# A change to a kernel

A Trainium2 kernel in raw Bass. Each change is traced through the code before it is run; then its result is given, and at the end why.

## The inputs

From the reference program:

~~~python
kernel_name = 'mk_vit_tower_d4_tok_img1024_r4_341d21'
~~~

The reference program's inputs, by name, type and shape:

~~~text
x: float32 [16, 3, 96, 96]
L0_tok_ln1_w: float32 [768]
L0_tok_ln1_b: float32 [768]
L0_tok_lin_w: float32 [768, 256]
L0_tok_lin_b: float32 [256]
L0_tok_ln2_w: float32 [256]
L0_tok_ln2_b: float32 [256]
L0_tok_pos_embedding: float32 [1, 37, 256]
L0_tok_cls_token: float32 [1, 1, 256]
L0_attn_qkv_w: float32 [768, 256]
L0_attn_qkv_b: float32 [768]
L0_attn_proj_w: float32 [256, 256]
L0_attn_proj_b: float32 [256]
L0_attn_rel_pos_emb: float32 [511, 256]
L0_ffn_Ws: float32 [256, 8]
L0_ffn_bs: float32 [8]
L0_ffn_Wg: float32 [8, 256, 688]
L0_ffn_Wu: float32 [8, 256, 688]
L0_ffn_Wd: float32 [8, 688, 256]
L1_attn_Wq: float32 [256, 256]
L1_attn_Wk: float32 [256, 256]
L1_attn_Wv: float32 [256, 256]
L1_attn_Wo: float32 [256, 256]
L1_attn_lq1: float32 [8]
L1_attn_lk1: float32 [8]
L1_attn_lq2: float32 [8]
L1_attn_lk2: float32 [8]
L1_attn_rms_w: float32 [16]
L1_ffn_gate_w: float32 [16, 256]
L1_ffn_expert_bias: float32 [16]
L1_ffn_w1: float32 [16, 256, 256]
L1_ffn_w2: float32 [16, 256, 256]
L1_ffn_w3: float32 [16, 256, 256]
L1_ffn_sw1: float32 [256, 256]
L1_ffn_sw2: float32 [256, 256]
L1_ffn_sw3: float32 [256, 256]
L2_attn_Wq: float32 [256, 1024]
L2_attn_Wk: float32 [256, 1024]
L2_attn_Wv: float32 [256, 1024]
L2_attn_Wo: float32 [1024, 256]
L2_attn_null_k: float32 [1, 16, 1, 64]
L2_attn_null_v: float32 [1, 16, 1, 64]
L2_attn_logit_scale: float32 [16]
L2_ffn_router_weight: float32 [64, 256]
L2_ffn_expert_bias: float32 [64]
L2_ffn_w1: float32 [64, 256, 128]
L2_ffn_w2: float32 [64, 128, 256]
L2_ffn_sw1: float32 [512, 256]
L2_ffn_sw2: float32 [256, 512]
L3_attn_Wq: float32 [256, 256]
L3_attn_Wv: float32 [256, 256]
L3_attn_Wo: float32 [256, 256]
L3_attn_Wg: float32 [256, 256]
L3_attn_beta: float32 [16]
L3_attn_ln_gamma: float32 [256]
L3_attn_ln_beta: float32 [256]
L3_ffn_gate_w: float32 [256, 16]
L3_ffn_gate_b: float32 [16]
L3_ffn_w1: float32 [16, 256, 352]
L3_ffn_b1: float32 [16, 352]
L3_ffn_w3: float32 [16, 256, 352]
L3_ffn_b3: float32 [16, 352]
L3_ffn_w2: float32 [16, 352, 256]
L3_ffn_b2: float32 [16, 256]
L3_ffn_sw1: float32 [256, 704]
L3_ffn_sb1: float32 [704]
L3_ffn_sw3: float32 [256, 704]
L3_ffn_sb3: float32 [704]
L3_ffn_sw2: float32 [704, 256]
L3_ffn_sb2: float32 [256]
~~~

## The kernel

This version passes the check below. Parts that the changes do not touch are left out, as marked.

~~~python
from contextlib import ExitStack
import numpy as np
import concourse.bass as bass
from concourse import mybir
ALU = mybir.AluOpType
ACT = mybir.ActivationFunctionType
AX = mybir.AxisListType
F32 = mybir.dt.float32
F32R = mybir.dt.float32r
BF16 = mybir.dt.bfloat16
P = 128
B, T, D = 16, 37, 256
N = B * T
HN = N // 2
# ... lines 15 to 17 left out
HP = PB // 2
PD = 768
PK = PD // P
KD = D // P
H = 16
OFFSETS = 2 * T - 1
# ... lines 24 to 31 left out
class AttentionPlan:
    def __init__(self, dv, keys, subs, before):
        self.dv, self.keys, self.subs = dv, keys, subs
        self.chunks = H * dv // P
# ... lines 36 to 39 left out
        self.steps = [(p, i) for p in range(B // 2) for i in range(subs)]
        self.group = B // 8 if subs == 2 else 1
        self.groups = B // 2 // self.group
        self.turn_at = [(g + 1) * self.group * subs - 1 for g in range(self.groups - 1)]
        self.out_lag = 2 if subs == 2 else 1
        self.at = sum(len(a.steps) for a in before)
        self.groups_at = sum(a.groups for a in before)
# ... lines 47 to 57 left out
        self.chunks = self.whole + self.tails
# ... lines 59 to 74 left out
        self.at = sum(2 * m.chunks for m in before)
# ... lines 76 to 85 left out
class NormPlan:
    def __init__(self, n, src, out, after, cols=N, kc=KD, ones="mean_d", w=None):
        self.n, self.src, self.out, self.after, self.cols = n, src, out, after, cols
# ... lines 89 to 95 left out
    at, out = 0, {}
# ... lines 97 to 108 left out
WEIGHTS_LO, WEIGHTS_LO_W = packed([("lin", PK * D), ("qkv0", KD * 3 * D), ("o0", KD * D),
# ... lines 110 to 112 left out
def vit_tower(nc, ins, out, last_stage=99):
    ctx = ExitStack()
    with ctx:
        sems = {}
        def sem(name):
            if name not in sems:
                sems[name] = ctx.enter_context(nc.semaphore(name))
            return sems[name]
        def sb(name, shape):
            return ctx.enter_context(nc.sbuf_tensor(name, shape, F32))
        def over(name, shape, at, base=None):
# ... lines 124 to 129 left out
        ps = ctx.enter_context(nc.psum_tensor("ps", [P, 8, BANK], F32))
# ... lines 131 to 185 left out
        att_w = {0: (region(WEIGHTS_LO, "qkv0", KD), region(WEIGHTS_LO, "o0", KD)),
# ... lines 187 to 199 left out
        mixed = arena[:, 0:KD * N].rearrange("p (k n) -> p k n", k=KD)
# ... lines 201 to 205 left out
        q_all = q_raw[:, :].rearrange("p (m n) -> p m n", m=8)
# ... lines 207 to 251 left out
        for l in range(4):
            norms.append(NormPlan(f"att{l}", h, xn, ("h_embed", 1) if l == 0 else (f"h_moe{l - 1}", 4)))
            if l == 3:
                norms.append(NormPlan("ema", mixed, normed3, ("mixed", 1), w="gamma"))
            norms.append(NormPlan(f"moe{l}", h, xn, (f"h_att{l}", 4)))
        for at, s in enumerate(norms):
# ... lines 258 to 264 left out
        def _(sp):
# ... lines 266 to 276 left out
            for l, m in enumerate(MOE):
# ... lines 278 to 303 left out
                def stream(c, place, i):
# ... lines 305 to 307 left out
                    if l == 2 and place == m.peeled - 1:
                        sp.wait_ge(sem("out_proj"), 4 * (l + 1))
# ... lines 310 to 325 left out
        def _(pe):
            def keep_busy(bank, n):
                busy = consts[:, 0:2 * P].bitcast(BF16)
                for _ in range(n):
                    pe.matmul(ps[:, bank, 0:BANK], busy[:, 0:P], busy, start=True, stop=True)
            def norm(s, free=3):
                means(s)
                if free is not None:
                    keep_busy(free, 4)
                variances(s, free)
            def means(s):
                for t in range(2):
                    pe.wait_ge(sem(s.after[0]), s.after[1] if s.src is not h else max(1, s.after[1] * (t + 1) // 2))
                    for k in range(s.kc):
                        mm = pe.matmul(ps[:, 4 + t, 0:s.hc], const(s.ones), s.src[:, k, t * s.hc:(t + 1) * s.hc],
                                       start=(k == 0), stop=(k == s.kc - 1))
                    mm.then_inc(sem("mean"), 1)
            def variances(s, free):
                for t, rows in s.tiles:
                    if s.kc_sq == s.kc and t in (0, 2):
                        pe.wait_ge(sem("square"), s.at + (1 if t == 0 else 2))
                    for k in range(s.kc_sq):
                        mm = pe.matmul(ps[0:rows, 6, t:t + 1], s.sq[:, k, t * P:t * P + rows], const(s.ones)[:, 0:1],
                                       start=(k == 0), stop=(k == s.kc_sq - 1))
                mm.then_inc(sem("var"), 1)
                if free is not None:
                    keep_busy(free, 5)
                pe.wait_ge(sem("rstd_ready"), s.index + 1)
                for t, rows in s.tiles:
                    bank, col = (7, t * P) if t < 3 else (6, (t - 2) * P)
                    mm = pe.matmul(ps[:, bank, col:col + rows], rstd[0:rows, t:t + 1].broadcast_to([rows, P]),
                                   ident[0:rows, 0:rows], start=True, stop=True)
                    if t in (2, TT - 1):
                        mm.then_inc(sem("rstd_spread"), 1)
            def project(l, w, chunks):
                pe.wait_ge(sem(f"att_w{0 if l == 1 else l}"), 16)
                j = 0
                order = ATT[l].order if l < 3 else [divmod(n, chunks) for n in range(3 * chunks)]
                for n, (kind, m) in enumerate(order):
                    m += kind * chunks
                    for t in range(2):
# ... lines 367 to 370 left out
                        for k in range(KD):
                            cols = slice(t * HN, (t + 1) * HN)
                            if l == 2:
# ... lines 374 to 380 left out
                                mm = pe.matmul(ps[:, j % 8, 0:HN], wl, x2_hi[:, k, cols], start=False, stop=(k == KD - 1))
                                continue
                            mm = pe.matmul(ps[:, j % 8, 0:HN], w[:, k, m * P:(m + 1) * P],
                                           xn[:, k, cols], start=(k == 0), stop=(k == KD - 1))
                        mm.then_inc(sem(f"proj{l}"), 1)
                        j += 1
            def attention(l):
                a = ATT[l]
                w_qkv, w_o = att_w[l]
# ... lines 390 to 392 left out
                for par in range(2):
                    pe.wait_ge(sem(f"proj_out{l}_{par}"), 3 * a.chunks)
                keep_busy(2, 10 if l < 2 else 1)
                def score(s):
                    p, i = a.steps[s]
                    if s >= 1:
                        pe.wait_ge(sem("scored"), a.at + s)
                    for img in range(2):
                        tok = (2 * p + img) * T
                        for m in range(a.chunks):
                            head = m * a.hpc
                            dst = ps[64 * img:64 * img + 64, head // 8,
                                     (head % 8) * S:(head % 8 + a.hpc) * S]
                            mm = pe.matmul(dst, q_all[:, i * a.chunks + m, tok:tok + 64],
                                           kb[:, m, :, 2 * p + img, :], start=(head % 8 == 0),
                                           stop=(head % 8 + a.hpc == 8), skip_group_check=True)
                    mm.then_inc(sem("score"), 1)
                def stack(p, r):
                    if p * a.rounds + r >= 1:
                        pe.wait_ge(sem(f"stacked_even{l}"), p * a.rounds + r)
                        pe.wait_ge(sem(f"stacked_odd{l}"), p * a.rounds + r)
                    for n in range(4):
                        img, m = divmod(4 * r + n, a.chunks)
                        mm = pe.transpose(ps[0:S, 4, n * P:(n + 1) * P], vv[:, m, 2 * p + img, :], ident)
                    mm.then_inc(sem(f"stack{l}"), 1)
                def turn_out(g):
                    if l == 1:
                        pe.wait_ge(sem("rms_normed"), g + 1)
                    else:
                        pe.wait_ge(sem("summed"), a.at + g + 1)
                    if g:
                        pe.wait_ge(sem("out_copied"), a.groups_at + g)
                    for n in range(a.group):
                        for m in range(a.chunks):
                            dst = ps[:, out_bank[l] + n // 2 + m // 4, (2 * n % 4 + m % 4) * P:(2 * n % 4 + m % 4 + 1) * P]
                            mm = pe.transpose(dst, out_view(l, g * a.group + n)[:, m * P:(m + 1) * P], ident)
                    mm.then_inc(sem("turned"), 1)
                def turn_probs(s):
                    p, i = a.steps[s]
                    pe.wait_ge(sem("exped"), a.at + s + 1)
                    if s >= 1:
                        pe.wait_ge(sem("probs_copied"), a.at + s)
                    if l == 2 and s >= 2:
                        pe.wait_ge(sem("out_copied"), a.groups_at + s - 1)
                    for g in range(8):
                        mm = pe.transpose(ps[:, 2 + g // 4, (g % 4) * P:(g % 4 + 1) * P],
                                          probs[:, s % 2, g * P:(g + 1) * P], ident)
                    mm.then_inc(sem("probs_turned"), 1)
                def values(s, part):
                    p, i = a.steps[s]
                    if part == 0:
                        ahead = 2 if l == 0 else 1
                        if s >= ahead:
                            pe.wait_ge(sem("summed"), a.at + s - ahead + 1)
                        keep_busy(value_banks(l, s), 1 if l == 2 else 2)
                        pe.wait_ge(sem("probs_copied"), a.at + s + 1)
                        pe.wait_ge(sem(f"stacked_even{l}"), (p + 1) * a.rounds)
                        pe.wait_ge(sem(f"stacked_odd{l}"), (p + 1) * a.rounds)
                    d1 = a.dv + 1
                    each = 16 // a.parts
                    for n in range(part * each, (part + 1) * each):
                        img, g = divmod(n, 8)
                        st = stack_view(a, 2 * (p % 2) + img)
                        if l == 2:
                            bank, col = 5 + g // 3, (g % 3) * 2 * d1
                        else:
                            bank, col = value_banks(l, s), g * 2 * d1
                        at = (g * 2 + img) * T
                        mm = pe.matmul(ps[64 * img:64 * img + 64, bank, col:col + 2 * d1], probs_t[:, at:at + 64],
                                       st[:, 2 * g:2 * g + 2, :].rearrange("p h d -> p (h d)"),
                                       start=(col == 0), stop=True, skip_group_check=True)
                    if part == a.parts - 1:
                        mm.then_inc(sem("valued"), 1)
                pe.wait_ge(sem("stack_ones"), l + 1)
                score(0)
                if l == 2:
                    pe.wait_ge(sem("null_v_ready"), 1)
                for r in range(a.rounds):
                    stack(0, r)
                    keep_busy(7, 2)
# ... lines 473 to 479 stand in the diff
                        score(s + 2)
                    if stacks:
                        stack(p + 1, 1 if a.rounds > 1 else 0)
                    values(s, 0)
                    if s - a.out_lag in a.turn_at:
                        turn_out(a.turn_at.index(s - a.out_lag))
                    if a.rounds > 1:
                        if stacks:
                            stack(p + 1, 2)
# ... lines 489 to 506 stand in the diff
                if l == 0:
                    pe.wait_ge(sem("router_w_in"), 32)
                for t in range(TT):
                    for k in range(KD):
                        mm = pe.matmul(ps[:, 0, t * m.e:(t + 1) * m.e], xn[:, k, t * P:(t + 1) * P],
                                       router_w[:, k, m.col:m.col + m.e], start=(k == 0), stop=(k == KD - 1))
# ... lines 513 to 519 stand in the diff
                        mm = pe.transpose(ps[0:m.e, 2 * n + t // 4, (t % 4) * P:(t % 4 + 1) * P],
                                          src[:, t, 0:m.e], ident)
                mm.then_inc(sem("gates_turned"), 1)
            def experts(l):
                m = MOE[l]
                hid_hi, hid_lo, w_hi, w_lo = split[m.glu]
                total = 2 * m.chunks
                def bank_of(place, t):
                    return 4 + 2 * t if m.glu else 4 + 2 * (place % 2) + t
                def split_product(dst, w_at, slot, xh, xl, first, last, **kw):
                    wh, wl = w_hi[:, slot, w_at:w_at + P], w_lo[:, slot, w_at:w_at + P]
                    pe.matmul(dst, wh, xh, start=first, stop=False, **kw)
                    pe.matmul(dst, wh, xl, start=False, stop=False, **kw)
                    return pe.matmul(dst, wl, xh, start=False, stop=last, **kw)
                def up(place, i, t):
                    slot = place % RING
                    if t == 0:
                        pe.wait_ge(sem("w_lo_done"), m.chunks_at + i * RING + place + 1)
                    u = 2 * place + t
                    if m.glu and u >= 2:
                        pe.wait_ge(sem("act_done"), m.at + i * (2 * RING) + u - 1)
                        if u - 2 < 2 * m.shared_chunks:
                            pe.wait_ge(sem("hidden_done"), m.at + u - 1)
                        else:
                            pe.wait_ge(sem("gated_u"), m.at_glu + i * (2 * RING) + u - 1 - 2 * m.shared_chunks)
                    elif u >= 4:
                        pe.wait_ge(sem("act_done"), m.at + i * (2 * RING) + u - 3)
                    for n in range(2 if m.glu else 1):
                        for k in range(KD):
                            cols = slice(t * HN, (t + 1) * HN)
                            mm = split_product(ps[:, bank_of(place, t) + n, 0:HN], (n * KD + k) * P, slot,
                                               x_hi[:, k, cols], x_lo[:, k, cols], k == 0, k == KD - 1)
                    mm.then_inc(sem("up_done"), 1)
                def down(place, i, t):
                    slot = place % RING
                    hid = (2 * place + t) % m.slots
                    if 2 * place + t == 0:
                        pe.wait_ge(sem("gates_ready"), l + 1)
                    pe.wait_ge(sem("hid_lo_done"), m.at + i * (2 * RING) + 2 * place + t + 1)
                    for d in range(KD):
                        mm = split_product(ps[:, 2 * d + t, 0:HN], m.up_cols + d * P, slot, hid_hi[:, hid, :],
                                           hid_lo[:, hid, :], place == 0,
                                           2 * place + t >= total - 2, skip_group_check=True)
                    mm.then_inc(sem("down_done"), 1)
                def down_of(place, t, i):
                    u = 2 * place + t - m.lag
                    if u >= 0:
                        down(u // 2, i, u % 2)
                def body(c, place, i):
                    for t in range(2):
                        up(place, i, t)
                        if 2 * place + t == m.lag - 1:
# ... lines 572 to 578 stand in the diff
                    if m.bias and place == m.peeled - 1:
                        for d in range(KD):
                            for t in range(2):
                                pe.matmul(ps[:, 2 * d + t, 0:HN], b2[0:m.e, d * P:(d + 1) * P],
                                          gates_t[0:m.e, t * HN:(t + 1) * HN], start=False, stop=False,
                                          skip_group_check=True)
                pe.wait_ge(sem("x_split"), 2 * l + 2)
                chunk_walk(pe, m, body)
                for u in range(total - m.lag, total):
                    down(u // 2, 0, u % 2)
            pe.wait_ge(sem("consts_in"), 16)
            keep_busy(3, 12)
            s = norm_of["patch"]
            for k in range(PK):
                if k % (PK // 2) == 0:
                    pe.wait_ge(sem(f"patches_in{k // (PK // 2)}"), 16)
                for t in range(2):
                    mm = pe.matmul(ps[:, 4 + t, 0:s.hc], const(s.ones), s.src[:, k, t * s.hc:(t + 1) * s.hc],
                                   start=(k == 0), stop=(k == PK - 1))
                    if k == PK - 1:
                        mm.then_inc(sem("mean"), 1)
            pe.wait_ge(sem("rel_summed"), 1)
            for key in range(T):
                at = T - 1 - key
                mm = pe.matmul(ps[0:64, 6 + key // 32, key % 32 * H:(key % 32 + 1) * H], const("shift")[0:OFFSETS, at:at + 64],
                               rel_sums, start=True, stop=True)
            mm.then_inc(sem("rel_turned"), 1)
            pe.wait_ge(sem("lin_w_scaled"), 1)
            for t in range(2):
                pe.wait_ge(sem("centred"), t + 1)
                for m in range(KD):
                    for k in range(PK):
                        mm = pe.matmul(ps[:, 2 * m + t, 0:HP], lin_scaled[:, k, m * P:(m + 1) * P],
                                       s.cen[:, k, t * HP:(t + 1) * HP], start=(k == 0), stop=(k == PK - 1))
            mm.then_inc(sem("embedded"), 1)
            pe.wait_ge(sem("bias0_ready"), 2)
            for m in range(KD):
                for k in range(PK):
                    mm = pe.matmul(ps[:, 7, m:m + 1], lin_w[:, k, m * P:(m + 1) * P], vec("ln1_b", k),
                                   start=(k == 0), stop=(k == PK - 1))
            mm.then_inc(sem("bias_embedded"), 1)
            pe.wait_ge(sem("squares_summed"), 1)
            variances(s, 5)
            keep_busy(5, 6)
            norm(norm_of["embed"])
            keep_busy(3, 14)
            for l in range(4):
                if last_stage < 2 * l + 1:
                    break
                norm(norm_of[f"att{l}"])
                if l < 3:
                    attention(l)
                else:
                    project(3, att_w[3][0], KD)
                    pe.wait_ge(sem("proj_out3_0"), 6)
                    pe.wait_ge(sem("gate_out3"), KD)
# ... lines 635 to 641 stand in the diff
                route(l)
                experts(l)
        @block.scalar
        def _(act):
            loaded = [0]
            def load_table(func):
                if loaded[0]:
                    act.wait_ge(sem("table_loaded"), loaded[0])
                loaded[0] += 1
                act.activation(act_scratch[:, :], ident[:, 0:1], func).then_inc(sem("table_loaded"), 1)
            def norm(s, after=None):
                load_table(ACT.Sqrt)
                squares(s)
                deviations(s)
                if after is not None:
                    load_table(after)
            def squares(s):
                for t in range(2):
                    act.wait_ge(sem("centred"), s.at + t + 1)
                    cols = slice(t * s.hc, (t + 1) * s.hc)
                    act.activation(s.sq[:, :, cols], s.cen[:, :, cols], ACT.Square).then_inc(sem("square"), 1)
            def deviations(s):
                act.wait_ge(sem("var"), s.index + 1)
                rows = s.tiles[-1][1]
                act.activation(std[:, 0:TT - 1], ps[:, 6, 0:TT - 1], ACT.Sqrt, bias=eps_col)
                act.activation(std[0:rows, TT - 1:TT], ps[0:rows, 6, TT - 1:TT], ACT.Sqrt,
                               bias=eps_col[0:rows]).then_inc(sem("std"), 1)
            def from_proj(l, j):
                act.wait_ge(sem(f"proj{l}"), j + 1)
            def attention(l):
                a = ATT[l]
                S = a.keys
                if l == 0:
                    act.wait_ge(sem("sub_scaled"), 1)
                def high_weights(n):
                    kind, m = a.order[n]
                    m += kind * a.chunks
                    if n == 0:
                        act.wait_ge(sem("att_w2"), 16)
                    if n >= RING:
                        act.wait_ge(sem("proj2"), 2 * (n - RING + 1))
                    act.activation(w2_hi[:, n % RING, :].rearrange("p (k n) -> p k n", k=KD),
                                   att_w[2][0][:, :, m * P:(m + 1) * P], ACT.Copy).then_inc(sem("w2_hi_done"), 1)
                if l == 2:
                    for n in range(RING - 1):
                        high_weights(n)
                    for t in range(2):
                        cols = slice(t * HN, (t + 1) * HN)
                        act.wait_ge(sem("normed_att2"), t + 1)
                        act.activation(x2_hi[:, :, cols], xn[:, :, cols], ACT.Copy).then_inc(sem("x2_hi_done"), 1)
                for j in range(0, 6 * a.chunks, 2):
                    kind, m = a.order[j // 2]
                    if l == 2 and 1 <= j // 2 <= 3 * a.chunks - RING + 1:
                        high_weights(j // 2 + RING - 2)
                    from_proj(l, j)
                    src = ps[:, j % 8, 0:HN]
                    imgs = src.rearrange("p (b s) -> p b s", b=B // 2)
                    done = sem(f"proj_out{l}_0")
                    if kind == 0 and l == 0:
                        act.activation(q_all[:, m, 0:HN], src, ACT.Identity, bias=small[:, m:m + 1],
                                       scale=0.25).then_inc(done, 1)
                    elif kind == 0 and l == 1:
                        act.activation(q_all[:, m, 0:HN], src, ACT.Identity, scale=small[:, 8:9])
                        act.activation(q_all[:, 2 + m, 0:HN], src, ACT.Identity, scale=small[:, 9:10]).then_inc(done, 1)
                    elif kind == 0:
                        if m == 0:
                            act.wait_ge(sem("logit_scale_ready"), 1)
                        act.activation(q_all[:, m, 0:HN], src, ACT.Identity, scale=small[:, 24 + m:25 + m]).then_inc(done, 1)
                    elif kind == 1:
                        for jh in range(a.hpc):
                            bias = small[:, 48 + 8 * m + jh:49 + 8 * m + jh] if l == 0 else 0.0
                            ins_ = act.activation(kblk_view(a)[:, m, jh, 0:B // 2, 0:T], imgs, ACT.Identity, bias=bias,
                                                  scale=head_mask(a)[:, jh:jh + 1])
                        ins_.then_inc(done, 1)
                    else:
                        bias = vec("v_b", m) if l == 0 else 0.0
                        act.activation(v_view(a)[:, m, 0:B // 2, 0:T], imgs, ACT.Identity, bias=bias).then_inc(done, 1)
                def stack_even(p, rounds):
                    for r in rounds:
                        act.wait_ge(sem(f"stack{l}"), p * a.rounds + r + 1)
# ... lines 722 to 735 left out
                for s, (p, i) in enumerate(a.steps):
                    stacks = s + 1 < len(a.steps) and a.steps[s + 1][1] == 0
                    if s + 1 < len(a.steps):
# ... lines 739 to 755 left out
                if l == 1:
                    load_table(ACT.Sqrt)
                    root_mean_square(a.groups - 1)
                copy_out(l, a, a.groups - 1)
# ... lines 760 to 762 left out
            def copy_out(l, a, g):
                act.wait_ge(sem("turned"), a.groups_at + g + 1)
                for n in range(a.group):
# ... lines 766 to 770 left out
                    dst = q_all[:, 0:a.chunks, 2 * p * T:2 * (p + 1) * T].rearrange("p m (i t) -> p m i t", i=2)
                    ins_ = act.activation(dst, src, ACT.Copy, scale=small[:, 10:11] if l == 1 else 1.0)
                ins_.then_inc(sem("out_copied"), 1)
# ... lines 774 to 841 left out
            for l in range(4):
# ... lines 843 to 847 left out
                else:
                    for j in range(0, 12, 2):
                        kind, m = divmod(j // 2, KD)
                        from_proj(3, j)
                        dst = (q_all, v_flat, gate3)[kind]
# ... lines 853 to 872 left out
        def _(pool):
# ... lines 874 to 883 left out
            for l in range(4):
# ... lines 885 to 905 left out
                for s in range(len(a.steps) if a else 0):
                    S = a.keys
# ... lines 908 to 911 left out
        def _(dve):
# ... lines 913 to 917 left out
            def centre(s):
                dve.wait_ge(sem(s.after[0]), s.after[1])
                for t in range(2):
                    cols = slice(t * s.hc, (t + 1) * s.hc)
                    dve.wait_ge(sem("mean"), s.at + t + 1)
# ... lines 923 to 945 left out
            def attention(l):
                a = ATT[l]
                S = a.keys
                def low_weights(n):
# ... lines 950 to 952 left out
                    dve.tensor_tensor(w2_lo[:, n % RING, :].rearrange("p (k n) -> p k n", k=KD),
                                      att_w[2][0][:, :, m * P:(m + 1) * P],
# ... lines 955 to 966 left out
                dve.memset(q_all[:, 0:a.subs * a.chunks, N:NPAD], 0.0).then_inc(sem("q_pad"), 1)
# ... lines 968 to 973 left out
                for j in range(1, 6 * a.chunks, 2):
# ... lines 975 to 981 left out
                    if kind == 0 and l == 0:
                        dve.tensor_scalar(q_all[:, m, HN:N], src, vec("q_b", m), 0.25, ALU.add, ALU.mult).then_inc(done, 1)
                    elif kind == 0 and l == 1:
                        for i in range(2):
                            ins_ = dve.tensor_scalar(q_all[:, 2 * i + m, HN:N], src, small[:, 8 + i:9 + i], None, ALU.mult)
                        ins_.then_inc(done, 1)
                    elif kind == 0:
                        dve.tensor_scalar(q_all[:, m, HN:N], src, small[:, 24 + m:25 + m], None, ALU.mult).then_inc(done, 1)
# ... lines 990 to 1007 left out
                def scored(s):
                    dve.wait_ge(sem("score"), a.at + s + 1)
                    if s >= 2:
                        dve.wait_ge(sem("exped"), a.at + s - 1)
                    src = ps[:, 0:2, 0:8 * S].rearrange("p b (h s) -> p b h s", h=8)
                    dst = scores[:, s % 2, 0:H * S].rearrange("p (b h s) -> p b h s", b=2, h=8)
                    if l == 0:
                        bias = bias0[:, :, :].rearrange("p (b h) s -> p b h s", b=2)
                    else:
                        bias = spread(spread(const("causal37" if S == T else "causal38"), 1, 8), 1, 2)
                    dve.tensor_tensor(dst, src, bias, ALU.add).then_inc(sem("scored"), 1)
                    dve.wait_ge(sem("scored"), a.at + s + 1)
                    dve.tensor_reduce(row_max[:, s % 2, :], scores[:, s % 2, 0:H * S].rearrange("p (h s) -> p h s", h=H),
                                      AX.X, ALU.max).then_inc(sem("maxed"), 1)
                def stack_odd(p, rounds):
                    for r in rounds:
                        dve.wait_ge(sem(f"stacked_even{l}"), p * a.rounds + r + 1)
                        if p >= 2:
                            dve.wait_ge(sem("valued"), a.at + (p - 1) * a.subs)
                        src, dst = stack_parts(a, p, r, 1)
                        dve.tensor_copy(dst, src).then_inc(sem(f"stacked_odd{l}"), 1)
                def summed(s):
                    p, i = a.steps[s]
                    d1 = a.dv + 1
                    dve.wait_ge(sem("valued"), a.at + s + 1)
                    if l != 1 and s >= 1:
                        dve.wait_ge(sem("turned"), a.groups_at + s)
                    if l == 2:
                        parts = [(ps[:, 5 + b, 0:n * d1].rearrange("p (h d) -> p h d", h=n), 6 * b, n)
                                 for b, n in enumerate((6, 6, 4))]
                    else:
                        parts = [(ps[:, value_banks(l, s), 0:H * d1].rearrange("p (h d) -> p h d", h=H), 0, H)]
                    for src, h0, n in parts:
                        ins_ = dve.reciprocal(sums_r[:, i, h0:h0 + n], src[:, :, a.dv])
                    link(ins_)
                    if i == 1:
                        link(dve.tensor_scalar(sums_r[:, 1, :], sums_r[:, 1, :], small[:, 11:12], None, ALU.mult))
                    out_p = out_view(l, p)
                    dst = (att_tmp[:, :] if i == 1 else out_p).rearrange("p (h d) -> p h d", h=H)
                    for n_, (src, h0, n) in enumerate(parts):
                        ins_ = dve.tensor_tensor(dst[:, h0:h0 + n, :], src[:, :, 0:a.dv],
                                                 spread(sums_r[:, i, h0:h0 + n], 2, a.dv), ALU.mult)
                    ins_.then_inc(sem("summed"), 1)
                    if i == 1:
                        dve.wait_ge(sem("summed"), a.at + s + 1)
                        link(dve.tensor_tensor(out_p, out_p, att_tmp[:, :], ALU.subtract))
                def group_view(g):
                    return g_ring[:, :, :].rearrange("p r n -> p (r n)")[:, g * a.group * D:(g + 1) * a.group * D]
                def mean_square(g):
                    o = group_view(g)
                    sq = v_raw_free[:, 0:a.group * D]
                    link(dve.tensor_tensor(sq, o, o, ALU.mult))
                    link(dve.tensor_reduce(rms[:, :], sq.rearrange("p (h d) -> p h d", d=a.dv), AX.X, ALU.add))
                    dve.tensor_scalar(rms[:, :], rms[:, :], 1.0 / a.dv, EPS, ALU.mult, ALU.add).then_inc(sem("mean_square"), 1)
                def rms_norm(g):
                    o = group_view(g).rearrange("p (h d) -> p h d", d=a.dv)
                    dve.wait_ge(sem("rms_ready"), g + 1)
                    link(dve.reciprocal(rms[:, :], rms[:, :]))
                    dve.tensor_tensor(o, o, spread(rms[:, :], 2, a.dv), ALU.mult).then_inc(sem("rms_normed"), 1)
                scored(0)
                stack_odd(0, range(a.rounds))
                scored(1)
                for s, (p, i) in enumerate(a.steps):
                    stacks = s + 1 < len(a.steps) and a.steps[s + 1][1] == 0
                    if stacks and a.rounds > 1:
                        stack_odd(p + 1, range(1))
                    if s + 2 < len(a.steps):
                        scored(s + 2)
                    if stacks:
                        stack_odd(p + 1, range(a.rounds)[1 if a.rounds > 1 else 0:])
                    if l == 1 and s - 2 in a.turn_at:
                        rms_norm(a.turn_at.index(s - 2))
                    summed(s)
                    if l == 1 and s in a.turn_at:
                        mean_square(a.turn_at.index(s))
                if l == 1:
                    mean_square(a.groups - 1)
                    rms_norm(a.groups - 1)
            def residual(l, bias):
                for t in range(2):
# ... lines 1088 to 1094 stand in the diff
                            ins_ = dve.tensor_tensor(h[:, m, cols], src, h[:, m, cols], ALU.add)
                        ins_.then_inc(sem(f"h_att{l}"), 1)
            def ema():
                for j in range(1, 8, 2):
                    kind, m = divmod(j // 2, KD)
                    dve.wait_ge(sem("proj3"), j + 1)
                    dve.tensor_copy((q_all, v_flat)[kind][:, m, HN:N], ps[:, j % 8, 0:HN]).then_inc(sem("proj_out3_1"), 1)
                dve.wait_ge(sem("decay_ready"), 1)
                dve.wait_ge(sem("proj_out3_0"), 4)
                dve.wait_ge(sem("proj_out3_1"), 4)
                for m in range(KD):
                    link(dve.tensor_tensor_scan(state[:, m, :], decay[:, m, :], v_flat[:, m, :], 0.0, ALU.mult, ALU.add))
                dve.tensor_tensor(mixed, q_all[:, 0:KD, 0:N], state, ALU.mult).then_inc(sem("mixed"), 1)
                norm(norm_of["ema"], "normed_ema")
                dve.wait_ge(sem("normed_ema"), 2)
                dve.wait_ge(sem("proj_out3_0"), 6)
                dve.wait_ge(sem("gate_out3"), 2)
                for k in range(KD):
                    ins_ = dve.scalar_tensor_tensor(mixed[:, k, :], normed3[:, k, :], vec("ln_beta", k), gate3[:, k, :],
                                                    ALU.add, ALU.mult)
                ins_.then_inc(sem("ema_gated"), 1)
            def route(l):
                m = MOE[l]
                E, K = m.e, m.k
                raw, logit, hit, gate = (router[n] for n in ("raw", "logit", "hit", "gate"))
                src = ps[:, 0, 0:TT * E].rearrange("p (t e) -> p t e", t=TT)
                bias = spread(vec("router_b", m.col, E), 1, TT)
                if l == 2:
                    link(dve.memset(gates_t[0:E, 0:N], 0.0))
                dve.wait_ge(sem("logits"), l + 1)
                link(dve.memset(logit[:, :, E:E + 8], SENTINEL))
                if l == 2:
                    dve.wait_ge(sem("sigmoid2"), 1)
                    link(dve.tensor_tensor(logit[:, :, 0:E], raw[:, :, 0:E], bias, ALU.add))
                elif l == 1:
                    link(dve.tensor_copy(raw[:, :, 0:E], src))
                    link(dve.tensor_tensor(logit[:, :, 0:E], raw[:, :, 0:E], bias, ALU.add))
                elif l == 0:
                    link(dve.tensor_tensor(logit[:, :, 0:E], src, bias, ALU.add))
                    link(dve.tensor_copy(raw[:, :, 0:E], logit[:, :, 0:E]))
                else:
                    link(dve.tensor_tensor(raw[:, :, 0:E], src, bias, ALU.add))
                    link(dve.tensor_reduce(r_small[:, 0, :], raw[:, :, 0:E], AX.X, ALU.max))
                    dve.tensor_tensor(gate[:, :, 0:E], raw[:, :, 0:E], spread(r_small[:, 0, :], 2, E),
                                      ALU.subtract).then_inc(sem("raw_shifted3"), 1)
                    dve.wait_ge(sem("raw_exp3"), 1)
                    link(dve.tensor_reduce(r_small[:, 1, :], gate[:, :, 0:E], AX.X, ALU.add))
                    link(dve.reciprocal(r_small[:, 2, :], r_small[:, 1, :]))
                    link(dve.tensor_tensor(raw[:, :, 0:E], gate[:, :, 0:E], spread(r_small[:, 2, :], 2, E), ALU.mult))
                    link(dve.tensor_copy(logit[:, :, 0:E], raw[:, :, 0:E]))
                for t in range(TT):
                    ins_ = dve.max(top8[:, t, :], logit[:, t, 0:E])
                link(ins_)
                link(dve.memset(top8[:, :, K:8], SENTINEL))
                for t in range(TT):
                    ins_ = dve.match_replace(hit[:, t, 0:E + 8], top8[:, t, :], logit[:, t, 0:E + 8], TAKEN)
                link(ins_)
                link(dve.tensor_scalar(hit[:, :, 0:E], hit[:, :, 0:E], TAKEN, None, ALU.is_equal))
                hits = hit[:, :, 0:E]
                if l in (0, 1):
                    link(dve.tensor_scalar(gate[:, :, 0:E], hits, -MASKED, MASKED, ALU.mult, ALU.add))
                    link(dve.tensor_tensor(gate[:, :, 0:E], gate[:, :, 0:E], raw[:, :, 0:E], ALU.add))
                    link(dve.tensor_reduce(r_small[:, 0, :], gate[:, :, 0:E], AX.X, ALU.max))
                    dve.tensor_tensor(gate[:, :, 0:E], gate[:, :, 0:E], spread(r_small[:, 0, :], 2, E),
                                      ALU.subtract).then_inc(sem(f"raw_shifted{l}"), 1)
                    dve.wait_ge(sem(f"raw_exp{l}"), 1)
                elif l == 2:
                    link(dve.tensor_tensor(gate[:, :, 0:E], raw[:, :, 0:E], hits, ALU.mult))
                else:
                    dve.tensor_tensor(gate[:, :, 0:E], raw[:, :, 0:E], hits, ALU.mult).then_inc(sem("gated"), 1)
                if l != 3:
                    link(dve.tensor_reduce(r_small[:, 1, :], gate[:, :, 0:E], AX.X, ALU.add))
                    if l == 2:
                        link(dve.tensor_scalar(r_small[:, 1, :], r_small[:, 1, :], 1e-20, None, ALU.add))
                    link(dve.reciprocal(r_small[:, 2, :], r_small[:, 1, :]))
                    dve.tensor_tensor(gate[:, :, 0:E], gate[:, :, 0:E], spread(r_small[:, 2, :], 2, E),
                                      ALU.mult).then_inc(sem("gated"), 1)
            def spread_gates(l):
                E = MOE[l].e
                dve.wait_ge(sem("gates_turned"), l + 1)
# ... lines 1175 to 1354 left out
        at, w = fields[name]
# ... lines 1356 to 1372 left out
    for name, src in (("ln1_w", "L0_tok_ln1_w"), ("ln1_b", "L0_tok_ln1_b"), ("lin_b", "L0_tok_lin_b"),
                      ("ln2_w", "L0_tok_ln2_w"), ("ln2_b", "L0_tok_ln2_b"), ("proj_b", "L0_attn_proj_b"),
                      ("gamma", "L3_attn_ln_gamma"), ("ln_beta", "L3_attn_ln_beta"), ("sb2", "L3_ffn_sb2")):
# ... lines 1376 to 1445 left out
~~~

## The check

Each version is built for the chip and then run in the instruction-level simulator with its race detector on. The run must end, and the outputs must be finite and agree with the reference within bounds. A version can fail by a data race, a semaphore race, a deadlock, NaN or inf, wrong values, a read of memory that it has not written, or a refusal by the build. The simulator fills memory that was never written with NaN and refuses most reads of bytes that still belong to an earlier tile.

## Change 1, to the kernel above

~~~diff
--- before.py
+++ after.py
@@ -473,7 +473,14 @@
                 score(1)
                 for s, (p, i) in enumerate(a.steps):
                     stacks = s + 1 < len(a.steps) and a.steps[s + 1][1] == 0
+                    if s == len(a.steps) - 1:
+                        pe.wait_ge(sem("out_copied"), a.groups_at + a.groups // 2)
+                        pe.wait_ge(sem("scored"), a.at + s + 1)
+                        if l == 2:
+                            out_job(w_o, a.chunks, q_all, 0, 0)
                     turn_probs(s)
+                    if s == len(a.steps) - 1:
+                        out_job(w_o, a.chunks, q_all, 1 if l == 2 else 0, 0)
                     if stacks and a.rounds > 1:
                         stack(p + 1, 0)
                     if s + 2 < len(a.steps):
@@ -489,18 +496,19 @@
                         values(s, 1)
                         if stacks:
                             stack(p + 1, 3)
-                keep_busy(4, (6, 9, 11)[l])
+                if l < 2:
+                    out_job(w_o, a.chunks, q_all, 1, 0)
+                keep_busy(4, (2, 5, 4)[l])
                 turn_out(a.groups - 1)
-                keep_busy(4, 4)
-                output(l, w_o, a.chunks, q_all, ("out_copied", a.groups_at + a.groups))
-            def output(l, w_o, chunks, src, after):
-                pe.wait_ge(sem(after[0]), after[1])
-                for t in range(2):
-                    for m in range(KD):
-                        for k in range(chunks):
-                            mm = pe.matmul(ps[:, 4 + 2 * m + t, 0:HN], w_o[:, k, m * P:(m + 1) * P],
-                                           src[:, k, t * HN:(t + 1) * HN], start=(k == 0), stop=(k == chunks - 1))
-                        mm.then_inc(sem("out_proj"), 1)
+                keep_busy(4, 3)
+                pe.wait_ge(sem("out_copied"), a.groups_at + a.groups)
+                for m in range(KD):
+                    out_job(w_o, a.chunks, q_all, m, 1)
+            def out_job(w_o, chunks, src, m, t):
+                for k in range(chunks):
+                    mm = pe.matmul(ps[:, 4 * t + m, 0:HN], w_o[:, k, m * P:(m + 1) * P],
+                                   src[:, k, t * HN:(t + 1) * HN], start=(k == 0), stop=(k == chunks - 1))
+                mm.then_inc(sem("out_proj"), 1)
             def route(l):
                 m = MOE[l]
                 pe.wait_ge(sem(f"normed_moe{l}"), 2)
@@ -513,7 +521,7 @@
                 mm.then_inc(sem("logits"), 1)
             def turn_gates(l):
                 m = MOE[l]
-                keep_busy(3, (2, 2, 13, 2)[l])
+                keep_busy(3, 13 if l == 2 else 0)
                 pe.wait_ge(sem("gated"), l + 1)
                 for n, src in enumerate([router["gate"], router["hit"]][:2 if l == 2 else 1]):
                     for t in range(TT):
@@ -572,7 +580,7 @@
                             turn_gates(l)
                             if not m.shared_chunks:
                                 pe.wait_ge(sem("gates_ready"), l + 1)
-                                keep_busy(1, 24)
+                                keep_busy(1, 18)
                             elif not m.glu:
                                 keep_busy(7, 8)
                         down_of(place, t, i)
@@ -635,7 +643,10 @@
                     keep_busy(3, 1)
                     norm(norm_of["ema"])
                     keep_busy(3, 14)
-                    output(3, att_w[3][1], KD, mixed, ("ema_gated", 1))
+                    pe.wait_ge(sem("ema_gated"), 1)
+                    for t in range(2):
+                        for m in range(KD):
+                            out_job(att_w[3][1], KD, mixed, m, t)
                 if last_stage < 2 * l + 2:
                     break
                 norm(norm_of[f"moe{l}"])
@@ -1088,7 +1099,7 @@
                     for m in range(KD):
                         cols = slice(t * HN, (t + 1) * HN)
                         dve.wait_ge(sem("out_proj"), 4 * l + 2 * t + m + 1)
-                        src = ps[:, 4 + 2 * m + t, 0:HN]
+                        src = ps[:, 4 * t + m, 0:HN]
                         if bias:
                             ins_ = dve.scalar_tensor_tensor(h[:, m, cols], src, vec(bias, m), h[:, m, cols], ALU.add, ALU.add)
                         else:
~~~

### Trace

1. Hunks in order.
   - Attention step loop: at the last step, PE gets waits on `out_copied` and `scored`, plus `out_job` calls for t=0 around `turn_probs(s)`.
   - Attention tail: `output` is replaced by `out_job`. The bank moves from `4 + 2 * m + t` to `4 * t + m`, and the `keep_busy(4, ...)` counts shrink.
   - `turn_gates` and `body`: `keep_busy` counts change on banks 3 and 1.
   - Layer 3: `output(3, ...)` becomes a wait on `ema_gated` and four `out_job` calls.
   - DVE `residual`: the read moves to `ps[:, 4 * t + m, 0:HN]`.

2. Bank map. Old (t,m): (0,0)=4, (0,1)=6, (1,0)=5, (1,1)=7. New: (0,0)=0, (0,1)=1, (1,0)=4, (1,1)=5. The reader in `residual` uses the same new formula, so writer and reader agree. HN = 592/2 = 296 fp32 = 1184 bytes, inside one 2 KiB bank.

3. Count and order of `out_proj`. `residual` waits for `4 * l + 2 * t + m + 1`, so the order must be (0,0), (0,1), (1,0), (1,1).
   - For l=0 and l=1: m=0 after the last `turn_probs`, m=1 after the loop (`if l < 2`), then the two t=1 jobs.
   - For l=2: m=0 before `turn_probs`, m=1 after it (`1 if l == 2 else 0`), then the two t=1 jobs.
   - For l=3: the t, m loops.
   
   Each layer gives four increments in that order, all from PE. The counts close.

4. Can the new wait on `out_copied` hang?
   - l=0 has one image pair per group and eight groups, so the wait is for 4. At s=6, `turn_out(5)` already waited for `groups_at + 5`.
   - l=1 has subs=2, so group=2, groups=4, `turn_at` = [3, 7, 11] and out_lag 2. The wait is for 2, and `turn_out(2)` at s=13 already waited for `groups_at + 2`.
   - l=2 waits for 4. The printed `turn_probs(6)` already waited for `groups_at + 5`.
   
   No new block arises.

5. Does the t=0 job read finished columns of `q_all`? Copies for pairs 0 to 3 fill columns `2 * p * T` to `2 * (p+1) * T`, which ends at 8*37 = 296 = HN. Four groups of one pair, or two groups of two, cover exactly that. Later ACT copies write from column 296 up, so they are disjoint from this read.

6. Are banks 0 and 1 free at the last step? They hold scores, read by DVE in `scored(s)` through `src = ps[:, 0:2, ...]`, whose add increments `scored`. The new `pe.wait_ge(sem("scored"), a.at + s + 1)` waits for the last of those adds. The last `score` call was at s = len-3, so PE writes no more scores. The following `tensor_reduce` reads SBUF `scores`, not PSUM. DVE reaches `scored(last)` two steps earlier, before it needs anything from this PE step, so no cycle forms.

7. Are banks 4 and 5 free when the t=1 jobs write them? Bank 4 held the stack transposes. The last `values` waited for `stacked_even` and `stacked_odd`, so its ACT and DVE readers are done. Bank 5 may hold values, and `value_banks` is in left-out lines. Its reader is `summed`. The last `turn_out` waits for `summed` (for l=1, `rms_normed`, which DVE increments after its `summed` steps), and the jobs come after that. This closes for every layer.

8. Who next touches the banks the projections occupy, before `residual` has read them? After attention, PE runs `norm(norm_of[f"moe{l}"])`, which begins with `means`. It writes `ps[:, 4 + t, 0:s.hc]`, so t=0 writes bank 4 and t=1 writes bank 5. Its guard is `pe.wait_ge(sem(s.after[0]), s.after[1] if s.src is not h else max(1, s.after[1] * (t + 1) // 2))`. The plan is `NormPlan(f"moe{l}", h, xn, (f"h_att{l}", 4))`, so src is h. The wait is max(1, 4*1//2) = 2 for t=0 and 4 for t=1.

9. What does `h_att` = 2 certify? In `residual` the line `ins_.then_inc(sem(f"h_att{l}"), 1)` stands inside the m loop, so increments come after (0,0), (0,1), (1,0), (1,1). The value 2 means DVE has read (0,0) and (0,1).
   - In the old map those were banks 4 and 6, so bank 4 was free for the t=0 mean, and banks 5 and 7 were free at 4.
   - In the new map those are banks 0 and 1. Bank 4 now holds (1,0), which DVE reads only in its third add.

10. Does anything else order the two at l=0? PE: the fourth `out_proj`, end of attention, `norm(moe0)`, wait `h_att0` >= 2, then matmul `start=True` into bank 4, columns 0:hc, with hc half of N. DVE: the second add increments `h_att0` to 2, then it waits for `out_proj` >= 3, then reads `ps[:, 4, 0:HN]`. PE already met that `out_proj` wait, so both are released together. PE needs `h_att0` = 4 only for t=1. No printed wait holds the bank 4 write until the third add completes. The PSUM page of the Trainium skill states that a PE write and a VectorE read of one bank and quadrant at once raise a collision. The bytes overlap as well.

11. Is the race confined to one layer? The moe norm follows the residual in each of the four layers with the same guard, so it recurs. Bank 5 is safe, since t=1 waits for 4, after both (1,0) and (1,1).

12. Remaining hunks. `keep_busy(3, 0)` runs an empty loop. The smaller counts remove only PE filler and no waits. The layer 3 wait on `ema_gated` keeps the old value 1.

13. Weighing. The added work inside attention is guarded. The fault is the bank renumbering against the half-way wait in `means`: PE writes bank 4 while DVE has yet to read, or is reading, the (1,0) projection. It appears on the first layer with nothing to order it. Wrong values could follow from the same overlap, but the race detector should report it first, so the forecast is a data race.

Verdict before the run: it fails with a data race (chance of passing: 4 in 100).

### Result

The version failed with a data race.

~~~text
PsumBankConflict: PSUM bank conflict (core 0): DVE READ(ps) and the earlier PE WRITE(ps) both use PSUM bank 4, partitions 0-31, and nothing orders them: the earlier instruction is PE instruction #527 and engine DVE is only synchronized with PE instructions through #523.
Prior Instruction I-1149 :  PE Matmult out=[dt.float32@ps_set+2048:[[4096, 128], [1, 296]]] in=[dt.float32@h_set+592:[[1184, 128], [1, 296]], dt.float32@consts_set+128:[[615, 128], [1, 128]]] start_tensor_calc=False stop_tensor_calc=True tile_size=(128, 128) tile_position=(0, 0)  update:S[mean]++1
Current Instruction I-7847 : DVE TensorScalarPtr wait:S[out_proj]>=3 out=[dt.float32@h_set+296:[[1184, 128], [1, 296]]] in=[dt.float32@ps_set+2048:[[4096, 128], [1, 296]], dt.float32@vecs_set+100:[[271, 128], [1, 1]], dt.float32@h_set+296:[[1184, 128], [1, 296]]] op0=AluOpType.add reverse0=False op1=AluOpType.add reverse1=False apply_transpose=False is_tensor_scalar_addr=False is_scalar_tensor_tensor=True is_tensor_tensor_scan=False negate_second_output=False  update:S[h_att0]++1
~~~

## Trying a fix

Steps 9 and 10 found it: the `mean` matmul, PE #527, and the DVE add waiting for `out_proj` >= 3 meet at `ps_set+2048`, bank 4. A repair must keep second-half projections off bank 4; moving banks keeps the half-way wait in `means` useful.

~~~diff
--- before.py
+++ after.py
@@ -507,5 +507,5 @@
             def out_job(w_o, chunks, src, m, t):
                 for k in range(chunks):
-                    mm = pe.matmul(ps[:, 4 * t + m, 0:HN], w_o[:, k, m * P:(m + 1) * P],
+                    mm = pe.matmul(ps[:, 5 * t + m, 0:HN], w_o[:, k, m * P:(m + 1) * P],
                                    src[:, k, t * HN:(t + 1) * HN], start=(k == 0), stop=(k == chunks - 1))
                 mm.then_inc(sem("out_proj"), 1)
@@ -1100,5 +1100,5 @@
                         cols = slice(t * HN, (t + 1) * HN)
                         dve.wait_ge(sem("out_proj"), 4 * l + 2 * t + m + 1)
-                        src = ps[:, 4 * t + m, 0:HN]
+                        src = ps[:, 5 * t + m, 0:HN]
                         if bias:
                             ins_ = dve.scalar_tensor_tensor(h[:, m, cols], src, vec(bias, m), h[:, m, cols], ALU.add, ALU.add)
~~~

The t=1 jobs now use banks 5 and 6. The mean of t=1 writes bank 5 only after `h_att` reaches 4, and `variances` writes bank 6 behind `square`, which follows `centre` and the whole residual. Before the t=1 jobs, the waits in `turn_out` and on `out_copied` clear attention's readers of both banks, which the old map also used. Counts stay unchanged. Left-out bank choices and a fault hidden in the early t=0 jobs remain the risk. Chance of passing: 89 in 100.

The patched version passed the check.

The pass confirms that moving the t=1 projections to banks 5 and 6, in writer and reader alike, cures the fault; the patched version was not run on a chip. No wait is added, and the half-way wait in `means` stays. Keeping the second-half projections off bank 4 was one repair, not the only one: a wait for `h_att` at 3 before the t=0 mean would also order the read of (1,0) before that write. Nothing further to mend shows in the printed lines. The left-out bank choices were named as a risk.

## Why change 1 failed

Here, where counts alone order PE and DVE, a bank that holds an unread projection may be written again only after a count that certifies its own read. The half-way wait in `means` gives 2 of 4 increments, which `residual` makes per (t, m), so 2 covers only the t=0 projections. In the passing kernel, `4 + 2 * m + t` put (0,0) in bank 4, which is read by then.

A chip could be harmed too: the PSUM page of the Trainium skill says that colliding reads mostly return wrong data.

The trace in hindsight. Steps 8 to 10 decided it, and they hold: the half-way wait of 2, the increment per (t, m), and bank 4 holding (1,0). The message confirms the 296 columns, which step 10 took from `hc` without its printed definition.

Step 7 is false in "This closes for every layer": layer 3 runs `project` and the ema norm, so the cited `turn_out` and `summed` waits do not exist there. Its cover is the wait on `ema_gated`.

Step 7 also rested partly on left-out lines: `out_bank` and `value_banks` are not printed. In the patched version's pass the checker objects to nothing in the early jobs on banks 0 and 1, or in the `out_copied` and `scored` waits. Step 11's recurrence in later layers was not seen in a run, since the failing run stopped at layer 0. No second fault showed.

To carry over. When results are renumbered across PSUM banks, find the next writer of each bank and check that the waits before it, its own or earlier ones on its engine, certify the read of the result now stored there, above all where that writer waits for only part of a count.
